# A change to a kernel

A Trainium2 kernel in raw Bass. Each change is traced through the code before it is run; then its result is given, and at the end why.

## The inputs

From the reference program:

~~~python
kernel_name = 'mk_xattn_seq_d1_seqx_r8_172d52'
_drawn_inputs = setup_inputs
def setup_inputs(seed: int=0):
    np.random.seed(seed)
    _w = jnp.asarray
    def _rec_inputs():
        import jax
        import jax.numpy as jnp
        _rk = jax.random.key(seed)
        x = 7.22e-05 + 1 * jax.random.normal(jax.random.fold_in(_rk, 1), (8, 100, 128), jnp.float32)
        _lenS = 100 - jax.random.randint(jax.random.fold_in(_rk, 7), (8,), 0, max(1, 100 // 4) + 1, jnp.int32)
        _lenS2 = 1444 - jax.random.randint(jax.random.fold_in(_rk, 8), (8,), 0, max(1, 1444 // 4) + 1, jnp.int32)
        _ctx_1024P = jax.random.normal(jax.random.fold_in(_rk, 11), (8, 16, 128), jnp.float32)
        _ctx_1024c = jax.random.dirichlet(jax.random.fold_in(_rk, 511), 0.3 * jnp.ones((16,), jnp.float32), (8, 1444))
        _ctx_1024t = jnp.einsum('bsk,bkd->bsd', _ctx_1024c, _ctx_1024P)
        _ctx_1024t = _ctx_1024t * jax.lax.rsqrt(jnp.mean(jnp.square(_ctx_1024t)) + 1e-12) * 0.953939
        ctx_1024 = 4.13588e-05 + 0.999923 * (_ctx_1024t + 0.3 * jax.random.normal(jax.random.fold_in(_rk, 611), (8, 1444, 128), jnp.float32))
        return (x, ctx_1024)
    x, ctx_1024 = _rec_inputs()
    def _L0_xattn_setup():
        import jax, jax.numpy as jnp
        import numpy as np
        N_HEAD, M_DIM, K_DIM, V_DIM = (16, 128, 64, 64)
        LN_EPS = 1e-05
        key = jax.random.key(seed)
        ks = jax.random.split(key, 10)
        B, L = (4, 256)
        q = jax.random.normal(ks[0], (B, L, M_DIM), dtype=jnp.float32)
        k = jax.random.normal(ks[1], (B, L, M_DIM), dtype=jnp.float32)
        v = jax.random.normal(ks[2], (B, L, M_DIM), dtype=jnp.float32)
        s = 1.0 / np.sqrt(M_DIM)
        W_qs = jax.random.normal(ks[3], (M_DIM, N_HEAD * K_DIM), dtype=jnp.float32) * s
        W_ks = jax.random.normal(ks[4], (M_DIM, N_HEAD * K_DIM), dtype=jnp.float32) * s
        W_vs = jax.random.normal(ks[5], (M_DIM, N_HEAD * V_DIM), dtype=jnp.float32) * s
        fc_w = jax.random.normal(ks[6], (N_HEAD * V_DIM, M_DIM), dtype=jnp.float32) * (1.0 / np.sqrt(N_HEAD * V_DIM))
        fc_b = jnp.zeros((M_DIM,), dtype=jnp.float32)
        ln_g = jnp.ones((M_DIM,), dtype=jnp.float32)
        ln_b = jnp.zeros((M_DIM,), dtype=jnp.float32)
        return {'q': q, 'k': k, 'v': v, 'W_qs': W_qs, 'W_ks': W_ks, 'W_vs': W_vs, 'fc_w': fc_w, 'fc_b': fc_b, 'ln_g': ln_g, 'ln_b': ln_b}
    _L0_xattn_all = _L0_xattn_setup()
    _L0_xattn_in = {k: v for k, v in _L0_xattn_all.items() if k in ('W_qs', 'W_ks', 'W_vs', 'fc_w', 'fc_b', 'ln_g', 'ln_b')}
    del _L0_xattn_all
    return {'x': x, 'ctx_1024': ctx_1024, 'L0_xattn_W_qs': _L0_xattn_in['W_qs'], 'L0_xattn_W_ks': _L0_xattn_in['W_ks'], 'L0_xattn_W_vs': _L0_xattn_in['W_vs'], 'L0_xattn_fc_w': _L0_xattn_in['fc_w'], 'L0_xattn_fc_b': _L0_xattn_in['fc_b'], 'L0_xattn_ln_g': _L0_xattn_in['ln_g'], 'L0_xattn_ln_b': _L0_xattn_in['ln_b']}
def setup_inputs(seed=0):
    import zlib
    import numpy as np
    out = dict(_drawn_inputs(seed))
    spreads = {'L0_xattn_fc_b': (0.0, 0.1), 'L0_xattn_ln_g': (1.0, 0.2), 'L0_xattn_ln_b': (0.0, 0.1)}
    factors = {}
    for name, (base, spread) in spreads.items():
        noise = np.random.default_rng([zlib.crc32(name.encode()), seed]).standard_normal(out[name].shape)
        drawn = base * np.exp(spread * noise) if base else spread * noise
        out[name] = jnp.asarray(drawn.astype(out[name].dtype))
    for name, factor in factors.items():
        out[name] = (out[name] * factor).astype(out[name].dtype)
    return out
~~~

## The kernel

This version passes the check below. Parts that the changes do not touch are left out, as marked.

~~~python
from contextlib import ExitStack
import concourse.bass as bass
from concourse import mybir
F32 = mybir.dt.float32
F32R = mybir.dt.float32r
U16 = mybir.dt.uint16
ALU = mybir.AluOpType
ACT = mybir.ActivationFunctionType
AX = mybir.AxisListType
P = 128
HEADS = 16
WARM_UP, KEEP_WARM = 8, 3
# ... lines 13 to 15 left out
SLOTS = 12
CHUNKS = 3
CS = SLOTS // CHUNKS
QG = 4
RING = 5
TBANKS = 2
GROUPS = [range(0, 3), range(3, 6), range(6, 9), range(9, 13)]
NG = len(GROUPS)
PRODUCT_SLOTS = [4, 4, 4, 5, 3, 4, 4, 4, 4, 4, 3, 2, 3]
PROJ_STEP = 4
PARTS = 4
PS = SLOTS // PARTS
TURNED_BUFS = 3
SETS = [range(1, 4), range(4, 8)]
STAGES = [3, 2]
LOOP, LAST = 4, 5
BEFORE = {1: [0], 2: [1], 3: [2], LOOP: [3, LOOP], LAST: [LOOP]}
CTX_HALVES = {7: [0], 8: [1], 9: [2], 10: [3]}
SIDES = [{t: [("proj", 0)] if kind and t == PROJ_STEP else [] for t in range(13)}
         for kind in range(LAST)] + [{PROJ_STEP: [("proj", 0)]}]
for kind, t, e in ((0, 3, ("M", 1)), (0, 3, ("M", 2)), (0, 4, ("M", 3)), (1, 3, ("X", 1))):
# ... lines 37 to 39 left out
for n, (kind, t) in enumerate(Q_STEPS):
    SIDES[kind][t].append(("Q", n))
def cross_attention(nc, x, ctx, w_q, w_k, w_v, fc_w, fc_b, ln_g, ln_b, out):
    B, Q, D = x.shape
    K = ctx.shape[1]
    V = fc_w.shape[1]
    ROWS = HEADS * Q
    TILES = -(-ROWS // P)
# ... lines 48 to 52 left out
    LOW = slice(64, 64 + REST)
    assert [b for some in SETS for b in some] == list(range(1, B)) and len(Q_STEPS) == len(SETS) * HEADS
    assert D == P and V == P and Q <= P and TILES == GROUPS[-1].stop
    assert 32 < REST and STACK <= P and LOW.stop <= STACK and LOW.start % 32 == 0
    def full_slots(c):
        return range(CS * c, min(CS * c + CS, FULL))
    def keys_of(s):
        return slice(P * s, P * s + P) if s < FULL else slice(P * FULL, K)
    WIDTH = [512, 512, K - 1024]
    START = [0, 512, 1024]
    assert CS * P == 512 and 0 < WIDTH[-1] <= 512
    def rows(t):
        return min(P, ROWS - P * t)
    def group_of(t):
        return next(g for g in range(NG) if t in GROUPS[g])
    def group_rows(g):
        return sum(rows(t) for t in GROUPS[g])
    def ready_heads(g):
        return P * GROUPS[g].start // Q
    NC = CHUNKS * TILES
    def by_dma(kind):
        return [group.start for group in GROUPS if kind or group.start]
    def by_pe(kind):
        return [t for t in range(TILES) if t not in by_dma(kind)]
# ... lines 77 to 83 left out
        before = by_dma(kind).index(t)
        return before if kind == 0 else b * len(by_dma(1)) + (len(by_dma(0)) - len(by_dma(1)) + before)
    def parts(kind):
        made = []
        for t in by_dma(kind):
            made += [("w", t, p) for p in range(PARTS)]
            if kind != LAST:
                made += {3: [("c", 0), ("c", 1)], 6: [("c", 2), ("c", 3)]}.get(t, [])
        return made
    def part_no(b, *key):
        kind = LAST if b == B - 1 else min(b, LOOP)
        return sum(len(parts(min(n, LOOP))) for n in range(b)) + parts(kind).index(key)
    QBLOCKS = HEADS // QG
    QB = QG * Q
# ... lines 98 to 103 left out
    def set_rows(i):
        return slice(Q * (SETS[i].start - 1), Q * (SETS[i].stop - 1))
    def sides(kind, t):
        return SIDES[kind].get(t, [])
    def step_entries(kind, t):
        scores = [("s", t + 1, c) for c in range(CHUNKS)] if (kind, t) != (LAST, TILES - 1) else []
        return scores + [(what, t, n) for what, n in sides(kind, t)]
    LAST_PROJ, LAST_PRODUCT = ("s", TILES, 0), ("s", TILES, 1)
    PV_BANK, T0_BANK, T1_BANK = RING, RING + 1, RING + 2
# ... lines 113 to 116 left out
    LATE = {(0, 0): ("q", 1), (0, 1): ("A", 4), (0, 2): ("A", 5), (1, 0): ("q", 2), (1, 1): ("wvT", 0),
            (1, 2): ("wvT", 1), (2, 0): ("q", 3), (2, 1): ("M", 0), (2, 2): ("X", 0)}
    LATE_STEPS = GROUPS[0].stop
    BY_ACT = [("wkT", 0), ("A", 1), ("A", 3), ("A", 5), ("wvT", 0), ("M", 0), ("M", 2)]
    in_sides = [e for t in range(TILES) for e in sides(0, t) if e[0] == "M"]
    plain = [e for e in early + list(LATE.values()) + in_sides if e[0] not in ("s", "q", "ctxT", "X")]
    bank_of = [{} for _ in range(LAST + 1)]
    first_bank = bank_of[0]
    first_bank.update(early_bank)
    for t in range(LATE_STEPS):
        for c in range(CHUNKS):
            n = CHUNKS * t + c
            first_bank["s", t + 1, c] = (0, 4, PV_BANK, 3)[n % 4]
# ... lines 130 to 136 stand in the diff
        first_bank[e] = TURN[i % RING]
    for kind in range(1, LAST + 1):
        entries = [e for t in range(TILES) for e in step_entries(kind, t)]
# ... lines 140 to 146 stand in the diff
        PRODUCT[t] = range(taken % SLOTS, taken % SLOTS + count)
        taken += count
    assert all(sum(len(PRODUCT[t]) for t in group) == SLOTS for group in GROUPS)
    def filled(e):
        return plain.index(e) + 1
    with ExitStack() as stack:
        def sb(name, shape, dt=F32):
            return stack.enter_context(nc.sbuf_tensor(name, shape, dt))
        def sem(name):
            return stack.enter_context(nc.semaphore(name))
# ... lines 157 to 165 left out
        cut = sb("cut", [P, 1])
        ctxT_hi = sb("ctxT_hi", [P, 2, K], F32R)
        next_at = nc.sbuf_base
        ctxT_lo = sb("ctxT_lo", [P, 2, P * SLOTS], F32R)
        ctxT_whole = nc.alloc_sbuf_tensor_at("ctxT_whole", [P, 2, P * SLOTS], F32, offset=next_at)
        q_hi = sb("q_hi", [P, TILES * P], F32R)
        q_lo = sb("q_lo", [P, TILES * P], F32R)
        weights = sb("weights", [P, 2, P * SLOTS])
        turned_halves = [sb(f"turned{i}", [P, 2 * PS, P], U16) for i in range(TURNED_BUFS)]
        joined = [sb(f"joined{i}", [P, PS, P]) for i in range(PARTS)]
        halves = [part[:, :, :].rearrange("p s r -> p (s r)").bitcast(U16) for part in joined]
        wt_hi = [sb(f"wt_hi{i}", [P, SLOTS, group_rows(2 + i)], F32R) for i in range(2)]
        wt_lo = [sb(f"wt_lo{i}", [P, FULL, group_rows(2 + i)], F32R) for i in range(2)]
        mx = sb("mx", [P, TILES, CHUNKS])
        neg_max = sb("neg_max", [P, TILES])
        row_sum = sb("row_sum", [P, TILES, CHUNKS])
        total = sb("total", [P, TILES])
        recip = sb("recip", [P, TILES])
        recip_rows = sb("recip_rows", [P, P * len(GROUPS[-1])])
        merged_at = nc.sbuf_base
        A = sb("A", [P, HEADS, P])
        attended = nc.alloc_sbuf_tensor_at("attended", [P, ROWS], F32, offset=merged_at)
        M = sb("M", [P, HEADS, P])
        xT = sb("xT", [P, Q])
        xT_hi, xT_lo = sb("xT_hi", [P, (B - 1) * Q], F32R), sb("xT_lo", [P, (B - 1) * Q], F32R)
        x_in = sb("x_in", [Q, B, P])
# ... lines 192 to 202 left out
        rows_in = sb("rows_in", [Q, 3, P])
        y = sb("y", [Q, P])
        y_sum, neg_mean, squares = sb("y_sum", [Q, 1]), sb("neg_mean", [Q, 1]), sb("squares", [Q, 1])
        squared = zeros[0:Q, :]
        z = x_in
        var = sb("var", [Q, B])
        std = sb("std", [Q, B])
        rstd = sb("rstd", [Q, B])
        q_store_hi = nc.dram_tensor("q_store_hi", [B - 1, P, ROWS], F32, kind="Internal").ap()
        q_store_lo = nc.dram_tensor("q_store_lo", [B - 1, P, ROWS], F32, kind="Internal").ap()
        recip_line = nc.dram_tensor("recip_line", [NG, P * len(GROUPS[-1])], F32, kind="Internal").ap()
        ring = [stack.enter_context(nc.psum_tensor(f"ring{i}", [P, 512], F32)) for i in range(RING)]
# ... lines 215 to 221 left out
        x_first_loaded, x_loaded, wv_loaded = sem("x_first_loaded"), sem("x_loaded"), sem("wv_loaded")
        wq_loaded = [sem(f"wq_loaded{i}") for i in range(2)]
        wk_loaded = [sem(f"wk_loaded{i}") for i in range(2)]
        fc_loaded, rows_loaded, ctx_loaded = sem("fc_loaded"), sem("rows_loaded"), sem("ctx_loaded")
# ... lines 226 to 228 left out
        x_res_ready = sem("x_res_ready")
# ... lines 230 to 232 left out
        exp_done = sem("exp_done")
# ... lines 234 to 238 left out
        turned_done = [sem(f"turned_done{i}") for i in range(PARTS)]
# ... lines 240 to 242 left out
        total_ready = sem("total_ready")
        recip_ready = sem("recip_ready")
# ... lines 245 to 249 left out
        xT_ready, xT_hi_done, xT_lo_done = sem("xT_ready"), sem("xT_hi_done"), sem("xT_lo_done")
        q_stored = [[sem(f"q_stored{i}_{j}") for j in range(STAGES[i])] for i in range(len(SETS))]
        q_loaded = [sem(f"q_loaded{i}") for i in range(QBLOCKS)]
        ctxT_ready, ctxT_hi_done, ctxT_lo_done = sem("ctxT_ready"), sem("ctxT_hi_done"), sem("ctxT_lo_done")
# ... lines 254 to 261 left out
        def ctx_part(b, p):
            return ctxT_whole[:, b % 2, P * PS * p:P * PS * (p + 1)]
        def ctx_columns(p):
            return slice(P * PS * p, min(P * PS * (p + 1), K))
        def batches(body):
            for b in range(B - 1):
                body(b, min(b, LOOP))
            body(B - 1, LAST)
        def read_out(e, b):
            what, t, n = e
            if what == "s":
                return exp_done, b * NC + (CHUNKS * t + n + 1)
            if what == "Q":
                return q_lo_done, QBLOCKS + n + 1
            if what == "X":
# ... lines 277 to 280 left out
        def stage_of(n):
            i, h = set_of(n)
            w = Q * len(SETS[i])
# ... lines 284 to 298 left out
        def bank_free(e, b, kind):
# ... lines 300 to 307 left out
            ends = {[f for f in in_order[k] if bank_of[k][f] == mine][-1] for k in BEFORE[kind]}
# ... lines 309 to 332 left out
        def _(sp):
            sp.dma_start(w_in[:, 0:WHALF], w_q[:, 0:WHALF]).then_inc(wq_loaded[0], 16)
            sp.dma_start(x_in[:, 0, :], x[0]).then_inc(x_first_loaded, 16)
# ... lines 336 to 340 left out
            sp.dma_start(x_in[:, 1:, :], x[1:].rearrange("b q d -> q b d")).then_inc(x_loaded, 16)
            sp.dma_start(fc_in[:, :, :], fc_w.rearrange("(n p) d -> p n d", p=P)).then_inc(fc_loaded, 16)
            for n, row in enumerate((fc_b, ln_g, ln_b)):
                sp.dma_start(rows_in[:, n, :], row.rearrange("(a d) -> a d", a=1).broadcast_to([Q, P]))\
                  .then_inc(rows_loaded, 16)
            sp.wait_ge(start_filled, filled(("wqT", 1)))
            sp.dma_start(w_in[:, :], w_v).then_inc(wv_loaded, 16)
            def store_reciprocals(b, g):
                n = len(GROUPS[g])
                sp.wait_ge(recip_ready, b * NG + g + 1)
                sp.dma_start(recip_line[g, 0:P * n].rearrange("(p t) -> p t", t=n),
                             recip[:, GROUPS[g].start:GROUPS[g].stop]).then_inc(recip_stored, 16)
            def spread_reciprocals(b, g, first):
                n = len(GROUPS[g])
                sp.wait_ge(recip_stored, b * 16 * NG + 16 * (g + 1))
                if not (first and g == 0):
                    sp.wait_ge(attended_done, b * NG + g)
                sp.dma_start(recip_rows[:, 0:P * n], recip_line[g:g + 1, 0:P * n].broadcast_to([P, P * n]))\
                  .then_inc(rows_spread, 16)
            def store_queries(n):
                i, h = set_of(n)
                sp.wait_ge(q_lo_done, QBLOCKS + n + 1)
                for store, part in zip((q_store_hi, q_store_lo), stage_of(n)):
                    sp.dma_start(store[SETS[i].start - 1:SETS[i].stop - 1, :, Q * h:Q * h + Q].rearrange("b p q -> p b q"),
                                 part.rearrange("p (b q) -> p b q", q=Q).bitcast(F32))\
                      .then_inc(q_stored[i][h % STAGES[i]], 16)
            def load_queries(b, n, kind):
                if kind in (1, LOOP):
                    for stored in stored_to(0 if kind == 1 else 1, QG * n + QG - 1):
                        sp.wait_ge(*stored)
                sp.wait_ge(scores_ready, (b - 1) * NC + CHUNKS * (last_tile_of(n) + 1))
                part = slice(QB * n, QB * n + QB)
                for store, q in ((q_store_hi, q_hi), (q_store_lo, q_lo)):
                    sp.dma_start(q[:, part].bitcast(F32), store[bass.ds(b - 1, 1), :, part].rearrange("b p q -> p (b q)"))\
# ... lines 375 to 379 left out
            GROUP_STARTS = [group.start for group in GROUPS]
            def turn_part(m, words):
# ... lines 382 to 384 left out
                sp.dma_start_transpose(turned_halves[m % TURNED_BUFS][:, :, :], words).then_inc(turned_done[m % PARTS], 16)
# ... lines 386 to 389 left out
            def side_stores(kind, t):
                for what, n in sides(kind, t):
                    if what == "Q":
                        store_queries(n)
            def body(b, kind):
                for t in range(TILES):
                    g = group_of(t)
                    if t in by_dma(kind):
                        bb, gg = (b, g - 1) if g else (b - 1, NG - 1)
                        if g == 2 and kind != LAST:
# ... lines 400 to 403 left out
                        side_stores(*((kind, t - 1) if t else (min(b - 1, LOOP), TILES - 1)))
# ... lines 405 to 408 left out
                    if t == GROUPS[2].stop - 1 and kind != LAST:
                        turn_context(b, 2)
                        turn_context(b, 3)
                    if t == CTX_STEP and kind != LAST:
                        sp.wait_ge(ctx_lo_done, b * CHUNKS + CHUNKS)
                        if kind:
                            sp.wait_ge(halved, part_no(b - 1, "c", PARTS - 1) + 1)
# ... lines 416 to 419 left out
                    if t + 1 < TILES and t + 1 not in GROUP_STARTS:
                        side_stores(kind, t)
                    elif kind == LAST and t == TILES - 1:
# ... lines 423 to 425 left out
                    loads = FIRST_LOADS.get(t, []) if kind == 0 else LOADS.get(t, []) if kind != LAST else []
                    if kind == 1:
                        loads = SECOND_LOADS.get(t, []) + loads
                    for ahead, n in loads:
                        load_queries(b + ahead, n, LOOP if kind in (3, LOOP) else kind + ahead)
            batches(body)
            sp.wait_ge(result_ready, B - 1)
            sp.dma_start(out[0:B - 1].rearrange("b q d -> q b d"), z[:, 0:B - 1, :]).then_inc(stored, 16)
            sp.wait_ge(result_ready, B)
            sp.dma_start(out[B - 1], z[:, B - 1, :]).then_inc(stored, 16)
            sp.wait_ge(stored, 32)
        @block.gpsimd
        def _(pool):
# ... lines 439 to 444 left out
            for part in (q_hi, q_lo):
                pool.memset(part[:, ROWS:TILES * P].bitcast(F32), 0.0).then_inc(filler_set, 1)
# ... lines 447 to 454 left out
            def stack_rest(b):
                rest = ctx_in[0:STACK, FULL, :]
                pool.tensor_tensor(rest_hi[0:STACK, :], rest, one[0:STACK, 0, :].broadcast_to([STACK, P]), ALU.mult)\
                    .then_inc(rest_hi_done, 1)
                pool.wait_ge(rest_hi_done, b + 1)
                pool.tensor_tensor(rest_cut[0:STACK, :], rest_hi[0:STACK, :].bitcast(F32),
                                   cut[0:STACK, :].broadcast_to([STACK, P]), ALU.mult).then_inc(rest_cut_done, 1)
                pool.wait_ge(rest_cut_done, b + 1)
                pool.tensor_tensor(ctx_rest[0:STACK, :], rest, rest_cut[0:STACK, :], ALU.subtract)\
                    .then_inc(ctx_rest_done, 1)
            def context_halves(b, c, first):
                n = len(full_slots(c))
                part = (slice(0, P), slice(CS * c, CS * c + n))
                if c == 0:
                    pool.wait_ge(ctx_loaded, b * 64 + 64)
                if not first:
                    pool.wait_ge(pv_done, b * NG * CHUNKS + (c + 1 - CHUNKS))
                pool.tensor_tensor(ctx_hi[part], ctx_in[part], one[:, :, :].broadcast_to([P, n, P]), ALU.mult)\
# ... lines 473 to 476 left out
                pool.tensor_tensor(ctx_lo[part], ctx_in[part], ctx_hi[part].bitcast(F32), ALU.subtract)\
                    .then_inc(ctx_lo_done, 1)
            def halve(b, n, t, p):
                last_chunk = (P * PS * (p + 1) - 1) // (CS * P)
                pool.wait_ge(exp_done, b * NC + (CHUNKS * t + last_chunk + 1))
                if n:
                    pool.wait_ge(dma_lo_done, (n - 1) * PARTS + p + 1)
                    if p == PARTS - 1:
# ... lines 485 to 488 left out
            def halve_context(b, p):
                if p == 0:
                    pool.wait_ge(ctx_loaded, b * 64 + 128)
                    pool.wait_ge(scores_ready, b * NC)
                words = ctx_in[:, PS * p:PS * (p + 1), :].rearrange("p s d -> p (s d)").bitcast(U16)
                pool.tensor_copy(ctx_part(b + 1, p).bitcast(U16).rearrange("p (h k) -> p h k", h=2),
                                 words.rearrange("p (k h) -> p h k", h=2)).then_inc(halved, 1)
            def join(m, words):
                pool.wait_ge(turned_done[m % PARTS], (m // PARTS + 1) * 16)
                source = turned_halves[m % TURNED_BUFS]
                pool.tensor_copy(words.rearrange("p (k h) -> p h k", h=2),
                                 source[:, :, :].rearrange("p (h s) r -> p h (s r)", h=2)).then_inc(joined_done, 1)
            def join_weights(b, t, p):
# ... lines 502 to 513 stand in the diff
                    pool.wait_ge(*copied(("A", n)))
                for n in range(4):
                    part = (slice(0, P), slice(4 * n, 4 * n + 4))
                    pool.tensor_tensor(A_hi[part], A[part], one[:, :, :].broadcast_to([P, 4, P]), ALU.mult)\
                        .then_inc(A_hi_done, 1)
                    pool.wait_ge(A_hi_done, n + 1)
                    pool.tensor_tensor(A_lo[part], A[part], A_hi[part].bitcast(F32), ALU.subtract)\
                        .then_inc(A_lo_done, 1)
            def body(b, kind):
                first = kind == 0
                if first:
                    pool.wait_ge(filler_set, 5)
                    for c in range(CHUNKS):
                        context_halves(b, c, first)
                    merged_halves()
                for t in by_dma(kind):
                    n, g = dma_tile(b, kind, t), group_of(t)
                    halve(b, n, t, 0)
                    halve(b, n, t, 1)
                    if g > 1 or (g and not first):
                        low_part(n - 1, g - 1, 2)
                        low_part(n - 1, g - 1, 3)
# ... lines 536 to 541 stand in the diff
                        context_halves(b, 2, first)
                    join_weights(b, t, 0)
                    join_weights(b, t, 1)
                    if g == 0:
                        context_halves(b, 0, first)
                    if g == 2 and kind != LAST:
                        halve_context(b, 2)
                        halve_context(b, 3)
                    join_weights(b, t, 2)
# ... lines 551 to 556 stand in the diff
                        halve_context(b, 0)
                        halve_context(b, 1)
                    if g == 2 and kind != LAST:
                        join_context(b, 2)
                        join_context(b, 3)
# ... lines 562 to 574 stand in the diff
            def wait_for_bank(e, b, kind):
                for free in bank_free(e, b, kind):
                    pe.wait_ge(*free)
            def scores(dst, parity, t, c):
                lhs = slice(P * t, P * t + P)
                keys = slice(START[c], START[c] + WIDTH[c])
                o = dst[:, 0:WIDTH[c]]
                pe.matmul(o, q_hi[:, lhs], ctxT_hi[:, parity, keys], start=True, stop=False)
                pe.matmul(o, q_hi[:, lhs], ctxT_lo[:, parity, keys], start=False, stop=False)
                pe.matmul(o, q_lo[:, lhs], ctxT_hi[:, parity, keys], start=False, stop=True).then_inc(scores_ready, 1)
            def transpose_ctx(dst, c):
                for i in range(CS):
                    s = CS * c + i
                    n = P if s < FULL else REST
                    last = pe.transpose(dst[:, P * i:P * i + n], ctx_in[0:n, s, :], ident[0:n, 0:n])
                last.then_inc(ctxT_ready, 1)
            def project_queries(dst, n):
                for i in range(QG):
                    last = pe.matmul(dst[:, Q * i:Q * i + Q], A[:, QG * n + i, :], xT[:, :],
                                     start=True, stop=True)
                last.then_inc(q_ready, 1)
            def transpose_x(dst, some):
                for i, b in enumerate(some):
                    last = pe.transpose(dst[:, Q * i:Q * i + Q], x_in[:, b, :], ident[0:Q, 0:Q])
                return last
            def project_set(dst, n):
                i, h = set_of(n)
                o = dst[:, 0:Q * len(SETS[i])]
# ... lines 603 to 607 left out
            def transpose_w(dst, source, n):
                for i in range(4):
                    pair = 4 * n + i
                    last = pe.transpose(dst[:, P * i:P * i + P], source[:, P * pair:P * pair + P], ident[:, :])
                return last
            def merge(dst, right, e):
                for i, h in enumerate(range(HEADS)[heads_of(e)]):
                    half = slice(KD * (h % 2), KD * (h % 2) + KD)
                    last = pe.matmul(dst[:, P * i:P * i + P], wT[half, h // 2, :], right[half, h // 2, :],
                                     start=True, stop=True)
                return last
# ... lines 619 to 621 left out
            def start(e):
                dst = banks[first_bank[e]]
                wait_for_bank(e, 0, 0)
                kind, n = e[0], e[1]
                if kind == "xT":
                    pe.wait_ge(x_first_loaded, 16)
                    done = transpose_x(dst, range(1))
                elif kind == "X":
                    pe.wait_ge(x_loaded, 16)
                    transpose_x(dst, SETS[n]).then_inc(xT_ready, 1)
                elif kind in ("wqT", "wkT", "wvT"):
                    if kind == "wvT":
                        pe.wait_ge(wv_loaded, 16)
                    else:
                        pe.wait_ge((wq_loaded if kind == "wqT" else wk_loaded)[n], 16)
                    done = transpose_w(dst, wk_in if kind == "wkT" else w_in, n)
                elif kind == "A":
                    pe.wait_ge(*copied(("wqT", n // 4)))
                    pe.wait_ge(*copied(("wkT", n // 4)))
                    done = merge(dst, wkT, e)
                elif kind == "M":
                    pe.wait_ge(fc_loaded, 16)
                    pe.wait_ge(*copied(("wvT", n // 2)))
                    done = merge(dst, fc_in, e)
                elif kind == "ctxT":
                    pe.wait_ge(ctx_loaded, 64)
                    transpose_ctx(dst, n)
                elif kind == "q":
                    pe.wait_ge(*copied(("xT", 0)))
                    pe.wait_ge(*copied(("A", min(2 * n, 4))))
                    pe.wait_ge(*copied(("A", min(2 * n, 4) + 1)))
                    project_queries(dst, n)
                else:
                    pe.wait_ge(ctxT_lo_done, e[2] + 1)
                    pe.wait_ge(q_lo_done, 1)
                    pe.wait_ge(filler_set, 3)
                    scores(dst, 0, 0, e[2])
                if kind not in ("ctxT", "q", "s", "X"):
                    done.then_inc(start_filled, 1)
# ... lines 661 to 667 left out
            def body(b, kind):
                first, last = kind == 0, kind == LAST
                def next_scores(t, c):
                    e = ("s", t + 1, c)
                    dst = bank(e, kind)
                    ahead = t == TILES - 1
                    tile, at = (0, b + 1) if ahead else (t + 1, b)
                    if c == 0 and (tile == 0 or q_block_of(tile) > q_block_of(tile - 1)):
                        if first and not ahead:
# ... lines 677 to 679 left out
                    if ahead:
                        last_part = min((c + 1) * CS * P - 1, K - 1) // (PS * P)
                        pe.wait_ge(ctxT_lo_done, CHUNKS + b * PARTS + last_part + 1)
                    wait_for_bank(e, b, kind)
                    scores(dst, at % 2, tile, c)
                def transpose_weights(t, c):
                    k = turn(kind, t, c)
                    dst = tbank[k % TBANKS]
                    pe.wait_ge(exp_done, b * NC + (CHUNKS * t + c + 1))
                    if first and k < TBANKS:
# ... lines 690 to 703 left out
                def side(t, what, n):
# ... lines 705 to 709 left out
                    elif what == "Q":
                        project_set(dst, n)
                    elif what == "X":
                        transpose_x(dst, SETS[n]).then_inc(xT_ready, 1)
                    else:
                        pe.wait_ge(attended_done, b * NG)
                        project_out(dst, 0, HEADS)
                def context_product(t, part=None):
# ... lines 718 to 723 left out
                    for s in slots:
                        c = s // CS
                        if s % CS == 0:
                            if g == 1:
                                pe.wait_ge(ctx_lo_done, b * CHUNKS + c + 1)
                            pe.wait_ge(wt_lo_done, turned(b, kind, turn(kind, GROUPS[g].start - 1, c) + 1 if g
                                                          else c + 1 - CHUNKS))
                        if kind or g > 1:
                            n = dma_tile(b, kind, GROUPS[g - 1].start) if g else dma_tile(b, kind, 0) - 1
                            if s % PS == 0:
                                pe.wait_ge(dma_lo_done, n * PARTS + (s // PS + 1))
# ... lines 735 to 738 left out
                        elif s == 0:
                            pe.wait_ge(attended_done, b * NG + g - 1)
                        product(g - 1 if g else NG - 1, s)
                for t in range(TILES):
                    ahead = not (last and t == TILES - 1)
                    for c in range(CHUNKS):
                        if ahead:
                            next_scores(t, c)
                        elif c != 1:
                            if c == 0:
                                wait_for_bank(LAST_PROJ, b, kind)
                                pe.wait_ge(attended_done, b * NG + 2)
# ... lines 751 to 780 left out
            for c in range(CHUNKS):
                if c == 0:
                    wait_for_bank(LAST_PRODUCT, B - 1, LAST)
                pe.wait_ge(wt_lo_done, turned(B, LAST, c + 1 - CHUNKS))
                for s in range(CS * c, CS * c + CS):
                    n = dma_tile(B - 1, LAST, GROUPS[-1].start)
                    if s % PS == 0:
                        pe.wait_ge(dma_lo_done, n * PARTS + (s // PS + 1))
                    if s == FULL:
                        pe.wait_ge(dma_rest_done, n + 1)
                    product(NG - 1, s, bank(LAST_PRODUCT, LAST))
            pe.wait_ge(attended_done, B * NG - 1)
            project_out(bank(LAST_PROJ, LAST), ready_heads(2), ready_heads(3))
            pe.wait_ge(attended_done, B * NG)
            project_out(bank(LAST_PROJ, LAST), ready_heads(3), HEADS)
        @block.scalar
        def _(act):
            act.dma_start(wk_in[:, 0:WHALF], w_k[:, 0:WHALF]).then_inc(wk_loaded[0], 16)
            load_full(act, 0)
            def exp_chunk(src, b, t, c):
                done = act.activation(weights[:, t % 2, START[c]:START[c] + WIDTH[c]], src[:, 0:WIDTH[c]], ACT.Exp,
                                      bias=neg_max[:, t:t + 1], accum_out=row_sum[:, t, c:c + 1])
                if c == CHUNKS - 1:
                    again = src[:, WIDTH[c] - REST:WIDTH[c]].rearrange("p (a k) -> p a k", a=1)
                    done = act.activation(weights[:, t % 2, K:K + 2 * REST].rearrange("p (a k) -> p a k", a=2),
                                          again.broadcast_to([P, 2, REST]), ACT.Exp, bias=neg_max[:, t:t + 1])
                done.then_inc(exp_done, 1)
# ... lines 808 to 810 left out
            def set_high(src, n):
# ... lines 812 to 818 left out
                act.activation(stage_of(n)[0], src[:, 0:Q * len(SETS[i])], ACT.Copy).then_inc(q_hi_done, 1)
            def xT_high(src, n):
                act.wait_ge(xT_ready, n + 1)
                act.activation(xT_hi[:, set_rows(n)], src[:, 0:Q * len(SETS[n])], ACT.Copy).then_inc(xT_hi_done, 1)
            def next_ctxT_high(b, p):
                part = ctx_columns(p)
                act.wait_ge(joined_done, part_no(b, "c", p) + 1)
                act.activation(ctxT_hi[:, (b + 1) % 2, part], ctxT_whole[:, (b + 1) % 2, part], ACT.Copy)\
                   .then_inc(ctxT_hi_done, 1)
            def ctxT_high(src, c):
                act.wait_ge(ctxT_ready, c + 1)
                act.activation(ctxT_hi[:, 0, START[c]:START[c] + WIDTH[c]], src[:, 0:WIDTH[c]], ACT.Copy)\
                   .then_inc(ctxT_hi_done, 1)
            def start(e):
                src = banks[first_bank[e]]
                if e[0] == "q":
                    q_high(src, e[1])
                elif e[0] == "X":
                    xT_high(src, e[1])
                elif e[0] == "ctxT":
                    ctxT_high(src, e[1])
                elif e[0] == "s":
                    if e[2] == 0:
                        act.wait_ge(max_ready, 1)
                    exp_chunk(src, 0, 0, e[2])
                elif e in BY_ACT:
                    copy_start(e, src)
# ... lines 846 to 855 left out
            def side(b, t, kind):
                if t == PROJ_STEP + 1 and kind:
                    sum_squares(b)
                for what, n in sides(kind, t):
# ... lines 860 to 862 left out
                    elif what == "Q":
                        set_high(src, n)
                    elif what == "X":
                        xT_high(src, n)
            def body(b, kind):
                first, last = kind == 0, kind == LAST
                for t in range(TILES):
                    g = group_of(t)
                    r = rows(t)
                    at = P * (t - GROUPS[g].start)
# ... lines 873 to 877 left out
                    for c in range(CHUNKS):
                        if t - GROUPS[g].start == (GROUPS[g].start in by_dma(kind)) and not (first and g < 2):
                            act.wait_ge(pv_done, (b * NG + (g - 2)) * CHUNKS + c + 1)
# ... lines 881 to 885 left out
                        if first and t < LATE_STEPS and c < CHUNKS - 1:
                            start(LATE[t, c])
                    if not (last and t == TILES - 1):
                        tile, bb = (0, b + 1) if t == TILES - 1 else (t + 1, b)
                        act.wait_ge(max_ready, bb * TILES + tile + 1)
                        for c in range(CHUNKS):
# ... lines 892 to 895 left out
                            if tile - 2 in by_dma(kind) and c == 0:
                                act.wait_ge(halved, part_no(b, "w", tile - 2, PARTS - 1) + 1)
                            exp_chunk(src, bb, tile, c)
                    if first and t < LATE_STEPS:
                        start(LATE[t, CHUNKS - 1])
                    side(b, t, kind)
                    for p in CTX_HALVES.get(t, []) if not last else []:
                        next_ctxT_high(b, p)
            batches(body)
            act.wait_ge(var_ready, B - 1)
            act.activation(std[:, 0:B - 1], var[:, 0:B - 1], ACT.Sqrt).then_inc(std_ready, 1)
            sum_squares(B)
            act.wait_ge(var_ready, B)
            act.activation(std[:, B - 1:B], var[:, B - 1:B], ACT.Sqrt).then_inc(std_ready, 1)
        @block.vector
        def _(dve):
            def chunk_maximum(src, b, t, c):
                dve.wait_ge(scores_ready, b * NC + (CHUNKS * t + c + 1))
                dve.tensor_reduce(mx[:, t, c:c + 1], src[:, 0:WIDTH[c]], AX.X, ALU.max).then_inc(chunk_max, 1)
            def tile_maximum(b, t):
                dve.wait_ge(chunk_max, b * NC + CHUNKS * (t + 1))
                dve.tensor_reduce(neg_max[:, t:t + 1], mx[:, t, :], AX.X, ALU.max, negate=True)\
                   .then_inc(max_ready, 1)
            def set_low(src, n):
                high, low = stage_of(n)
                dve.wait_ge(q_hi_done, QBLOCKS + n + 1)
                dve.tensor_tensor(low, src[:, 0:Q * len(SETS[n // HEADS])], high.bitcast(F32), ALU.subtract)\
                   .then_inc(q_lo_done, 1)
            def xT_low(src, n):
                part = set_rows(n)
                dve.wait_ge(xT_hi_done, n + 1)
                dve.tensor_tensor(xT_lo[:, part], src[:, 0:Q * len(SETS[n])], xT_hi[:, part].bitcast(F32),
                                  ALU.subtract).then_inc(xT_lo_done, 1)
            def q_low(src, n):
                part = slice(QB * n, QB * n + QB)
# ... lines 931 to 941 stand in the diff
                dve.tensor_tensor(ctxT_lo[:, 0, part], src[:, 0:WIDTH[c]],
                                  ctxT_hi[:, 0, part].bitcast(F32), ALU.subtract).then_inc(ctxT_lo_done, 1)
            def attend(b, g, pv=pv):
                w = group_rows(g)
                at = P * GROUPS[g].start
                dve.wait_ge(rows_spread, b * NG * 16 + (g + 1) * 16)
                dve.wait_ge(pv_done, (b * NG + g) * CHUNKS + CHUNKS)
                n = len(GROUPS[g])
                by_tile = recip_rows[:, 0:P * n].rearrange("p (r t) -> p t r", t=n)
                full = w // P
# ... lines 952 to 958 left out
            def normalise(src, b, count):
                dve.wait_ge(proj_ready, count)
                dve.scalar_tensor_tensor(y[:, :], src[0:Q, 0:V], 1.0, x_in[:, b, :], ALU.mult, ALU.add,
# ... lines 962 to 965 left out
                dve.scalar_tensor_tensor(z[:, b, :], y[:, :], neg_mean[:, 0:1], rows_in[:, 1, :], ALU.add, ALU.mult)\
                   .then_inc(z_ready, 1)
            def variance(b, count):
                dve.wait_ge(squares_ready, count)
                dve.tensor_scalar(var[:, bass.ds(b, 1)], squares[:, :], 1.0 / V, LN_EPS, ALU.mult, ALU.add)\
                   .then_inc(var_ready, 1)
            def start(e):
                src = banks[first_bank[e]]
                if e[0] == "q":
                    q_low(src, e[1])
                elif e[0] == "X":
                    xT_low(src, e[1])
                elif e[0] == "ctxT":
                    ctxT_low(src, e[1])
                elif e[0] == "s":
                    chunk_maximum(src, 0, 0, e[2])
                    if e[2] == CHUNKS - 1:
                        tile_maximum(0, 0)
                elif e not in BY_ACT:
                    copy_start(e, src)
            def copy_start(e, src):
                dve.wait_ge(start_filled, filled(e))
                if e[0] == "xT":
                    copy = dve.tensor_copy(xT[:, :], src[:, 0:Q])
# ... lines 990 to 995 left out
                start(e)
            def step_before(b, t, kind):
                for what, n in sides(kind, t):
                    src = bank((what, t, n), kind)
                    if what == "M":
                        if (what, n) not in BY_ACT:
                            copy_start((what, n), src)
                    elif what == "Q":
                        set_low(src, n)
# ... lines 1005 to 1013 stand in the diff
                    g = group_of(t)
                    r = rows(t)
                    at = P * (t - GROUPS[g].start)
                    def next_maximum(c):
                        if last and t == TILES - 1:
                            return
                        tile, bb = (0, b + 1) if t == TILES - 1 else (t + 1, b)
                        chunk_maximum(bank(("s", t + 1, c), kind), bb, tile, c)
                        if c == CHUNKS - 1:
                            tile_maximum(bb, tile)
                    def low_half(c):
                        if t in by_dma(kind):
                            return
                        k = turn(kind, t, c)
                        n = len(full_slots(c))
                        part = slice(CS * c, CS * c + n)
                        dve.wait_ge(wt_hi_done, turned(b, kind, k + 1))
                        done = dve.tensor_tensor(wt_lo[g % 2][:, part, at:at + r], tbank[k % TBANKS][:, 0:n, 0:r],
                                                 wt_hi[g % 2][:, part, at:at + r].bitcast(F32), ALU.subtract)
                        if n < CS:
                            both = wt_hi[g % 2][LOW, FULL, at:at + r]
                            done = dve.tensor_tensor(both, tbank[k % TBANKS][LOW, n, 0:r], both.bitcast(F32),
                                                     ALU.subtract)
                        done.then_inc(wt_lo_done, 1)
# ... lines 1038 to 1042 left out
                    if t == GROUPS[g].start:
                        if first and g == 2:
# ... lines 1045 to 1047 left out
                        elif not first:
                            attend(b - 1, g + NG - 2)
                    if t - 2 in by_dma(kind):
                        high_part(t - 2, 0)
                        high_part(t - 2, 1)
                    if t == TILES - 1:
                        high_part(GROUPS[g].start, 2)
                        high_part(GROUPS[g].start, 3)
                    next_maximum(0)
                    if t == PROJ_STEP + 2 and not first:
                        variance(b - 1, b)
                    low_half(0)
                    next_maximum(1)
# ... lines 1061 to 1089 stand in the diff
                dve.reciprocal(rstd[:, b0:b1], std[:, b0:b1]).then_inc(rstd_ready, 1)
                dve.wait_ge(rstd_ready, count)
                dve.wait_ge(z_ready, b1)
                for b in range(b0, b1):
                    dve.scalar_tensor_tensor(z[:, b, :], z[:, b, :], rstd[:, b:b + 1], rows_in[:, 2, :],
                                             ALU.mult, ALU.add).then_inc(result_ready, 1)
            attend(B - 1, NG - 2)
            finish(0, B - 1, 1)
            attend(B - 1, NG - 1, bank(LAST_PRODUCT, LAST))
            normalise(bank(LAST_PROJ, LAST), B - 1, B)
            variance(B - 1, B)
            finish(B - 1, B, 2)
# ... lines 1102 to 1119 left out
~~~

## The check

Each version is built for the chip and then run in the instruction-level simulator with its race detector on. The run must end, and the outputs must be finite and agree with the reference within bounds. A version can fail by a data race, a semaphore race, a deadlock, NaN or inf, wrong values, a read of memory that it has not written, or a refusal by the build. The simulator fills memory that was never written with NaN and refuses most reads of bytes that still belong to an earlier tile.

## Change 1, to the kernel above

~~~diff
--- before.py
+++ after.py
@@ -130,7 +130,7 @@
             first_bank["t", t, c] = (T0_BANK, T1_BANK)[n % TBANKS]
             first_bank[LATE[t, c]] = (2, 1)[n % 2]
         assert not sides(0, t)
-    TURN = [4, 2, 3, 0, 1]
+    TURN = [4, 1, 3, 0, 2]
     entries = [e for t in range(LATE_STEPS, TILES) for e in step_entries(0, t)]
     ends = len(entries)
     for i, e in enumerate(entries):
@@ -140,7 +140,9 @@
         if kind == LAST:
             entries += [("s", TILES, c) for c in range(CHUNKS)]
         for i, e in enumerate(entries):
-            bank_of[kind][e] = TURN[(ends + i - len(entries)) % RING]
+            bank_of[kind][e] = TURN[(ends + i) % RING]
+        ends += len(entries)
+        assert kind != LOOP or len(entries) % RING == 0
     in_order = [list(banks) for banks in bank_of]
     PRODUCT, taken = {}, 0
     for t, count in enumerate(PRODUCT_SLOTS):
@@ -502,12 +504,26 @@
                 join(part_no(b, "w", t, p), joined[p][:, :, :].rearrange("p s r -> p (s r)").bitcast(U16))
             def join_context(b, p):
                 join(part_no(b, "c", p), ctx_part(b + 1, p).bitcast(U16))
+            def next_ctxT_low(b, p):
+                part, parity = ctx_columns(p), (b + 1) % 2
+                pool.wait_ge(ctxT_hi_done, CHUNKS + b * PARTS + p + 1)
+                pool.tensor_tensor(ctxT_lo[:, parity, part], ctxT_whole[:, parity, part],
+                                   ctxT_hi[:, parity, part].bitcast(F32), ALU.subtract).then_inc(ctxT_lo_done, 1)
             def low_part(n, g, p):
                 count = min(PS, FULL - PS * p)
                 slots = slice(PS * p, PS * p + count)
                 pool.wait_ge(*high_done(n, p))
                 pool.tensor_tensor(wt_lo[g % 2][:, slots, 0:P], joined[p][:, 0:count, :],
                                    wt_hi[g % 2][:, slots, 0:P].bitcast(F32), ALU.subtract).then_inc(dma_lo_done, 1)
+            def add_bias(part):
+                some = slice(0, SETS[0].stop) if part == 0 else slice(SETS[1].start, B)
+                pool.wait_ge(xT_ready, part + 1)
+                pool.wait_ge(x_first_loaded, 16)
+                pool.wait_ge(x_loaded, 16)
+                pool.wait_ge(rows_loaded, 48)
+                pool.tensor_tensor(x_in[:, some, :], x_in[:, some, :],
+                                   rows_in[:, 0:1, :].broadcast_to([Q, some.stop - some.start, P]), ALU.add)\
+                    .then_inc(x_res_ready, 1)
             def merged_halves():
                 pool.wait_ge(start_filled, filled(("wvT", 1)))
                 for n in range(6):
@@ -536,6 +552,9 @@
                     if g == 2 and kind != LAST:
                         join_context(b, 0)
                         join_context(b, 1)
+                    if g == NG - 1 and kind != LAST:
+                        next_ctxT_low(b, 0)
+                        next_ctxT_low(b, 1)
                     halve(b, n, t, 2)
                     halve(b, n, t, 3)
                     if g == 1 and not first:
@@ -551,6 +570,9 @@
                     join_weights(b, t, 3)
                     if g == 0:
                         context_halves(b, 1, first)
+                    if g == NG - 1 and kind != LAST:
+                        next_ctxT_low(b, 2)
+                        next_ctxT_low(b, 3)
                     low_part(n, g, 0)
                     low_part(n, g, 1)
                     if g == 1 and kind != LAST:
@@ -562,13 +584,8 @@
                     if g == NG - 1:
                         low_part(n, g, 2)
                         low_part(n, g, 3)
-                    if kind == 1 and t == 0:
-                        pool.wait_ge(xT_ready, len(SETS))
-                        pool.wait_ge(x_first_loaded, 16)
-                        pool.wait_ge(x_loaded, 16)
-                        pool.wait_ge(rows_loaded, 48)
-                        pool.tensor_tensor(x_in[:, :, :], x_in[:, :, :],
-                                           rows_in[:, 0:1, :].broadcast_to([Q, B, P]), ALU.add).then_inc(x_res_ready, 1)
+                    if kind in (0, 1) and g == NG - 1:
+                        add_bias(kind)
             batches(body)
         @block.tensor
         def _(pe):
@@ -931,11 +948,6 @@
                 dve.wait_ge(q_hi_done, n + 1)
                 dve.tensor_tensor(q_lo[:, part], src[:, 0:QB], q_hi[:, part].bitcast(F32), ALU.subtract)\
                    .then_inc(q_lo_done, 1)
-            def next_ctxT_low(b, p):
-                part, parity = ctx_columns(p), (b + 1) % 2
-                dve.wait_ge(ctxT_hi_done, CHUNKS + b * PARTS + p + 1)
-                dve.tensor_tensor(ctxT_lo[:, parity, part], ctxT_whole[:, parity, part],
-                                  ctxT_hi[:, parity, part].bitcast(F32), ALU.subtract).then_inc(ctxT_lo_done, 1)
             def ctxT_low(src, c):
                 part = slice(START[c], START[c] + WIDTH[c])
                 dve.wait_ge(ctxT_hi_done, c + 1)
@@ -1005,9 +1017,15 @@
                     elif what == "X":
                         xT_low(src, n)
                     else:
-                        if kind == 1:
-                            dve.wait_ge(x_res_ready, 1)
+                        if kind == 1 or b == SETS[1].start + 1:
+                            dve.wait_ge(x_res_ready, 1 if kind == 1 else 2)
                         normalise(src, b - 1, b)
+            def reciprocals(b, g):
+                tiles = slice(GROUPS[g].start, GROUPS[g].stop)
+                dve.wait_ge(exp_done, b * NC + CHUNKS * GROUPS[g].stop)
+                dve.tensor_reduce(total[:, tiles], row_sum[:, tiles, :], AX.X, ALU.add).then_inc(total_ready, 1)
+                dve.wait_ge(total_ready, b * NG + g + 1)
+                dve.reciprocal(recip[:, tiles], total[:, tiles]).then_inc(recip_ready, 1)
             def body(b, kind):
                 first, last = kind == 0, kind == LAST
                 for t in range(TILES):
@@ -1061,29 +1079,23 @@
                     if first and t < LATE_STEPS:
                         start(LATE[t, 0])
                     next_maximum(2)
+                    if t == GROUPS[g].start and (g or not first):
+                        reciprocals(*((b, g - 1) if g else (b - 1, NG - 1)))
+                    low_half(1)
+                    if first and t < LATE_STEPS:
+                        start(LATE[t, 1])
+                    step_before(b, t - 1, kind) if t else step_before(b - 1, TILES - 1, kind - 1) if kind == 1 else None
+                    low_half(2)
                     if t - 3 in by_dma(kind):
                         n, there = dma_tile(b, kind, t - 3), group_of(t - 3)
                         dve.wait_ge(*high_done(n, PARTS - 1))
                         both = wt_hi[there % 2][LOW, FULL, 0:P]
                         dve.tensor_tensor(both, joined[PARTS - 1][LOW, PS - 1, :], both.bitcast(F32), ALU.subtract)\
                            .then_inc(dma_rest_done, 1)
-                    low_half(1)
-                    if first and t < LATE_STEPS:
-                        start(LATE[t, 1])
-                    step_before(b, t - 1, kind)
-                    for p in CTX_HALVES.get(t - 1, []) if not last else []:
-                        next_ctxT_low(b, p)
-                    low_half(2)
                     if first and t < LATE_STEPS:
                         start(LATE[t, CHUNKS - 1])
-                    if t == GROUPS[g].stop - 1:
-                        tiles = slice(GROUPS[g].start, GROUPS[g].stop)
-                        dve.wait_ge(exp_done, b * NC + CHUNKS * GROUPS[g].stop)
-                        dve.tensor_reduce(total[:, tiles], row_sum[:, tiles, :], AX.X, ALU.add).then_inc(total_ready, 1)
-                        dve.wait_ge(total_ready, b * NG + g + 1)
-                        dve.reciprocal(recip[:, tiles], total[:, tiles]).then_inc(recip_ready, 1)
-                if first:
-                    step_before(b, TILES - 1, kind)
+                    if last and t == TILES - 1:
+                        reciprocals(b, g)
             batches(body)
             def finish(b0, b1, count):
                 dve.wait_ge(std_ready, count)
~~~

### Trace

1. The hunks, in order.
- `TURN` becomes `[4, 1, 3, 0, 2]`: the ring banks of kind 0 from step 3 on.
- `bank_of` for kinds 1 to 5 uses `(ends + i) % RING`, with `ends` accumulated and a new assert for LOOP.
- Pool gains `next_ctxT_low` (ctxT_lo, ctxT_whole, ctxT_hi, `ctxT_hi_done`, `ctxT_lo_done`) and `add_bias` (x_in, rows_in, `x_res_ready`).
- Pool calls `next_ctxT_low` in the g == 3 pass, parts 0 and 1 before `halve(.., 2)`, parts 2 and 3 after `join_weights(.., 3)`. `add_bias(kind)` ends that pass for kinds 0 and 1, and the whole-array add of kind 1 goes.
- DVE loses `next_ctxT_low` and waits for `x_res_ready` 1 or 2.
- DVE's reciprocals move to the first step of the following group, the rest subtraction goes behind `low_half(2)`, and `step_before` of kind 0's step 12 goes into kind 1's step 0.

2. Does the assert hold? LOOP runs for b = 4, 5, 6 with the same side numbers, so a numbered Q there would repeat. Its entries are 39 scores and one proj, 40 in all, and 40 % 5 = 0. The Q list is left out, but only a Q in LOOP would break the count. LAST has 36 + 1 + 3 = 40.

3. Do bank owners stay unambiguous? `bank_free` takes the last entry on a bank in each kind of `BEFORE`. For LOOP that is kinds 3 and LOOP. LOOP's length is a multiple of 5, so both end at the same phase, as under the old formula. The inner `ends` in `bank_free` is its own local. Kinds 1, 2, 3 and LAST have one predecessor. The waits are made from the tables, so they follow the new banks.

4. First entries under the new TURN. The LATE entries alternate `(2, 1)[n % 2]`: n = 7, M0, is last on bank 1; n = 8, X0, is last on bank 2. The early scores cycle `(0, 4, PV_BANK, 3)`: n = 5 ends on 4, n = 7 on 3, n = 8 on 0. The new order 4, 1, 3, 0, 2 is the order in which ACT reads those owners out. At step 3, s(4,1) now follows M0 on bank 1 and M2 follows X0 on bank 2. Both owners are copied out by step 2's work, so no cycle arises.

5. Kind 1, step 0 on DVE. It now takes maxima of tile 1's three chunks before reading kind 0's step-12 sides. Can PE need a side's bank first? With continuous rotation an entry reuses the bank of the entry five before. For s, s, s, Qa, Qb followed by s, s, s, the new scores reuse the three old scores, not Qa or Qb. With one Q they reuse the entry before the scores and the first two scores. The sides per step are partly left out; steps inside a kind already had this order with the same ring. The conditional expression reads as `step_before(b, t - 1)` for t > 0 and `step_before(0, 12, 0)` for kind 1 at t = 0, replacing the removed `if first:` call exactly once. The old t = 0 call looked up step -1 and did nothing.

6. Reciprocal counts. They run at (0,0) t=3, (0,1) t=6, (0,2) t=9, (0,3) in batch 1 t=0, and so on; (7,3) is run by `if last and t == TILES - 1`. So `total_ready` still reaches `b * NG + g + 1` in order, and RAW through `total` keeps its wait.

7. Does the delay close a cycle with SP? SP at t = 3 stores (b,0), waiting for `recip_ready` from DVE's step 3. Before that point DVE needs maxima of tile 4, exps through tile 2 and an attend whose spread belongs to an earlier group. At kind 1 t=0 the attend is (0,2), stored at SP's t=9. Tile 4's queries lie in blocks 0 and 1, and tile 3, scored a step earlier, already needed both. At t=0, tile 1 lies in block 0, already used for tile 0. The exact lines around SP's store are left out; nothing printed makes DVE need work behind it.

8. Overwrites after the delay. Reciprocals (b-1,3) read `row_sum[:, 9:13]` at batch b's t=0; ACT rewrites tile 9 at t=8 after `max_ready`, a later DVE increment. Group 0, read at t=3, is rewritten from t=12 on, also after a later `max_ready`. `recip` of a group is rewritten a batch later, after an attend that waited for `rows_spread`, hence `recip_stored`. Both close.

9. The rest subtraction. For tile 0 it runs at t=3, where `low_half` returns at once because 3 is in `by_dma`. PE's slot 11 of that group comes at t=5: counts 5, 3, 4 cover slots 0-4, 5-7, 8-11. For tile 9 it runs at t=12 on columns 0:128 of `wt_hi[1]`, while `low_half` uses columns 384 on. Pool's `halve(.., 3)` may wait for it (lines left out); ACT needs that halve at tile 5, during step 4, so DVE's step 3 can finish first.

10. `next_ctxT_low` on Pool, legality and data. All three operands are in SBUF; the Trainium skill forbids GpSimd PSUM operands. F32R outputs on Pool already occur in `ctx_lo` and `wt_lo`. The output overlays `ctxT_whole` element for element, at the same partitions, so each core stays in its own. ACT reads `ctxT_whole` and increments `ctxT_hi_done`; Pool waits for `CHUNKS + b * PARTS + p + 1`: batch 0, p = 0 gives 4, batch 6, p = 3 gives 31. That orders join, ACT read and overwrite. Part 3 covers 1152:1444, the same columns as before, and PE reads below K.

11. Does Pool block a partner? Parts 0 and 1 need ACT's ends of steps 7 and 8; `join_context` of both ran in the t=6 pass. Parts 2 and 3 need ACT through step 10. There ACT's tile 11 waits for `halved` of tile 9 part 3, issued before `next_ctxT_low(b, 2)`. ACT's `pv_done` wait at t=10 concerns group 1, whose low parts ended in the t=6 pass. PE's step 10 uses slots 4-6 of group 2; tile 6's low parts all precede Pool's new calls. PE needs `ctxT_lo_done` at t=12, and Pool's path to part 3 needs no DVE step 12: the `low_part(n, g, 0)` calls come later. No cycle.

12. `ctxT_lo_done` now has two incrementing engines. Can a Pool increment meet PE's start waits for 1 to 3? Pool's first increment needs ACT's fourth high copy, after exps that needed `max_ready`, which needed scores, which PE issued after those waits. DVE's three increments also precede its `max_ready`. So Pool's increments are ordered behind them.

13. `add_bias`. Part 0 writes x_in batches 0:4 after `xT_ready` 1; X0 transposes 1..3, and batch 0's xT transpose is earlier on PE, where the Trainium skill says matmuls complete in program order. Part 1 writes 4:8 in kind 1 after `xT_ready` 2, from X1 at kind 1 step 3. By then DVE may have written z[:, 0, :], the same tensor, but disjoint from 4:8. `normalise` of batch 0 waits for 1 in kind 1; batch 4 is normalised in b = 5 and waits for 2; DVE order covers the others. `add_bias(0)` needs DVE only through batch 0's t=12, and its consumer is at kind 1 t=5. One Pool queue increments the semaphore, 1 then 2. The broadcast is `[Q, 4, P]` both times.

14. The riskiest new access is Pool's in-place write of `ctxT_lo` over `ctxT_whole`; the wait on `ctxT_hi_done` closes it, and the ACT chain of step 12 closes its semaphore. Remaining doubt lies in the left-out side list and SP lines. The forecast is a pass.

Verdict before the run: it passes the check (chance of passing: 83 in 100).

### Result

The version passed the check. It also gave the right result on a Trainium2 chip.

## Why change 1 passed

A near version deadlocked:

~~~text
DeadlockException: Deadlock detected!
simulate(): machine quiescent with 50 timeline(s) still parked — deadlock:
  core 0 I-1143: parked on SemWait { wait: SyncWait { sync_type: semaphore, id: 141, ant_name: Some("pv_done"), wait_mode: sem_ge_imm, wait_value: Some(10), wait_reg: None }, receive_overhead_ns: 35 }
  core 0 I-195: parked on SemWait { wait: SyncWait { sync_type: semaphore, id: 149, ant_name: Some("q_lo_done"), wait_mode: sem_ge_imm, wait_value: Some(16), wait_reg: None }, receive_overhead_ns: 0 }
[cut]
~~~

From that version to this one:

~~~diff
--- before.py
+++ after.py
@@ -141,5 +141,7 @@
             entries += [("s", TILES, c) for c in range(CHUNKS)]
         for i, e in enumerate(entries):
-            bank_of[kind][e] = TURN[(ends + i - len(entries)) % RING]
+            bank_of[kind][e] = TURN[(ends + i) % RING]
+        ends += len(entries)
+        assert kind != LOOP or len(entries) % RING == 0
     in_order = [list(banks) for banks in bank_of]
     PRODUCT, taken = {}, 0
~~~

The weak place is kind 1's step 0 on DVE. It now takes all three `next_maximum` calls before `step_before(b - 1, TILES - 1, kind - 1)` reads kind 0's last sides. Previously `if first: step_before(b, TILES - 1, kind)` emptied them before batch 1 began, which protected the old bank formula.

`TURN[(ends + i) % RING]` with `ends += len(entries)` continues the rotation across kinds. With one or two sides after the three step-12 scores, the next three scores fall on banks owned five entries earlier, never on those sides. The side list is not printed.

The near version kept `ends + i - len(entries)`, which aligns only each kind's end. Unless a kind's length is a multiple of 5, its start skips the rotation, so a first score can take an unread side's bank. PE then waits for DVE's `set_low`, while DVE waits for that score.

The message fits. `QBLOCKS` is 4, so `q_lo_done` 16 is query set 11, waited for by PE's bank wait or `store_queries`. `pv_done` 10 is the first chunk of batch 0's group 3, which PE multiplies in batch 1; the waiter is likely Pool's `context_halves(1, 0, ...)`. The message names neither engine. The rule, that an in-order engine must not wait for a reader queued behind its own later output, follows from the code and this message.

The trace in hindsight. The forecast was right. Step 5 decided it: it asks whether PE can need an unread side's bank and closes that by the five-entry distance, for one or two sides. Step 14 then ranks another access as riskiest, though the near version broke at step 5's place.

Step 7 is false at "Tile 4's queries lie in blocks 0 and 1". A block has 400 rows and tile 4 covers 512 to 639, so it lies in block 1 alone; tile 3, rows 384 to 511, spans both. Its conclusion stands.

Steps 5, 7 and 9 rested on left-out lines: the side list, SP's store and Pool's wait in `halve`. The pass settles these doubts for this version.

To carry over. When a change moves the read of a rotating bank past later work on the same engine, check across each loop-kind boundary that the rotation does not give the unread bank to the output that this engine awaits first.
